# A change to a kernel

A Trainium2 kernel in Tile for eight cores. Each change is traced through the code before it is run; then its result is given, and at the end why.

## The inputs

From the reference program:

~~~python
kernel_name = 'mk_seq_postln_d1_jaxref_r4_2717a1'
~~~

The reference program's inputs, by name, type and shape, before any split over the cores:

~~~text
L0_attn_x: bfloat16 [16, 1024, 256]
L0_attn_Wq: bfloat16 [256, 256]
L0_attn_bq: bfloat16 [256]
L0_attn_Wk: bfloat16 [256, 256]
L0_attn_bk: bfloat16 [256]
L0_attn_Wv: bfloat16 [256, 256]
L0_attn_bv: bfloat16 [256]
L0_attn_Wo: bfloat16 [256, 256]
L0_attn_bo: bfloat16 [256]
L0_ffn_W1: bfloat16 [1024, 256]
L0_ffn_b1: bfloat16 [1024]
L0_ffn_W2: bfloat16 [256, 1024]
L0_ffn_b2: bfloat16 [256]
~~~

## The kernel

This version passes the check below.

~~~python
import math
import numpy as np
import ml_dtypes
import concourse.bass as bass
from concourse import mybir
BF = mybir.dt.bfloat16
F32 = mybir.dt.float32
AF = mybir.ActivationFunctionType
OP = mybir.AluOpType
AX = mybir.AxisListType
PSUM = bass.MemoryType.PSUM
B, S, D, H, HD, DFF = 2, 1024, 256, 16, 16, 1024
EPS_LN = 1e-5
EPS_Q = 1e-5
ALPHA = 1.3
VW = 32
def input_shard_spec():
    return {"L0_attn_x": (("core_a", "core_b", "hbm"), None, None)}
def _tables():
    inv = 1.0 / 10000.0 ** (np.arange(0, HD, 2, dtype=np.float32) / HD)
    fr = np.outer(np.arange(S, dtype=np.float32), inv.astype(np.float32))
    cos, sin = np.cos(fr), np.sin(fr)
    j = (np.arange(128) % HD) // 2
    sign = np.where(np.arange(128) % 2 == 0, -1.0, 1.0)
    ct = cos[:, j].T.astype(np.float32)
    st = (sin[:, j].T * sign[:, None]).astype(np.float32)
    tab = np.stack([ct.reshape(128, 2, 512), st.reshape(128, 2, 512)], axis=2)
    return np.ascontiguousarray(tab.reshape(128, 2048))
def _selectors():
    p = np.arange(128)
    r = p % 32
    sel = np.zeros((128, 8 + 256), np.float32)
    for par in range(2):
        own = (r // 16) == par
        slot = r == (16 if par == 0 else 0)
        sel[:, par * 4 + 0] = own
        sel[:, par * 4 + 1] = slot
        sel[:, par * 4 + 2] = ~slot
        for i in range(128):
            if own[i]:
                sel[i, 8 + par * 128 + (i // 32) * 32 + (16 if par == 0 else 0)] = -ALPHA / 256.0
    return sel
def kernel(tc, ins, outs):
    nc = tc.nc
    x_d = ins["L0_attn_x"]
    out_d = outs[0]
    bf = ml_dtypes.bfloat16
    idm_np = np.zeros((128, 256), np.float32)
    idm_np[:, 0:128] = np.eye(128)
    idm_np[np.arange(128) ^ 1, 128 + np.arange(128)] = 1.0
    idm_d = nc.inline_tensor(idm_np.astype(bf), name="c_idm")
    tab_d = nc.inline_tensor(_tables(), name="c_tab")
    sel_d = nc.inline_tensor(_selectors(), name="c_sel")
    import contextlib
    es = contextlib.ExitStack()
    with es:
        const = es.enter_context(tc.tile_pool(name="const", bufs=1))
        big = es.enter_context(tc.tile_pool(name="big", bufs=1))
        work = es.enter_context(tc.tile_pool(name="work", bufs=2))
        ptp = es.enter_context(tc.tile_pool(name="ptp", bufs=3))
        small = es.enter_context(tc.tile_pool(name="small", bufs=4))
        ps_s = es.enter_context(tc.tile_pool(name="ps_s", bufs=1, space=PSUM))
        ps_o = es.enter_context(tc.tile_pool(name="ps_o", bufs=1, space=PSUM))
        ps_m = es.enter_context(tc.tile_pool(name="ps_m", bufs=2, space=PSUM))
        idm = const.tile([128, 2, 128], BF, name="idm")
        nc.scalar.dma_start(out=idm[:], in_=idm_d[:, :].rearrange("p (r e) -> p r e", r=2))
        ident, swap = idm[:, 0, :], idm[:, 1, :]
        w_nat = {nm: work.tile([128, 2, D], BF, name=f"wn_{nm}", bufs=1) for nm in ("q", "k", "v", "o")}
        def load_w(eng, nm):
            eng.dma_start(out=w_nat[nm][:], in_=ins[f"L0_attn_W{nm}"][:, :].rearrange("(t p) d -> p t d", p=128))
        xs = [[big.tile([128, 4, D], BF, name=f"xs{b}{n}") for n in range(2)] for b in range(B)]
        def load_x(eng, b, n):
            eng.dma_start(out=xs[b][n][:], in_=x_d[b, n * 512:(n + 1) * 512, :].rearrange("(t p) d -> p t d", p=128))
        tab = [const.tile([128, 2, 512], F32, name=f"tab{n}") for n in range(2)]
        bcol = const.tile([128, 3, 2], BF, name="bcol")
        sel = const.tile([128, 8 + 256], F32, name="sel")
        load_w(nc.sync, "k")
        load_x(nc.sync, 0, 0)
        load_w(nc.scalar, "q")
        nc.scalar.dma_start(out=tab[0][:], in_=tab_d[:, 0:1024].rearrange("p (r s) -> p r s", r=2))
        for i, nm in ((0, "q"), (1, "k")):
            nc.gpsimd.dma_start(out=bcol[:, i, :], in_=ins[f"L0_attn_b{nm}"][:].rearrange("(m p) -> p m", p=128))
        load_x(nc.sync, 0, 1)
        nc.sync.dma_start(out=sel[:], in_=sel_d[:, :])
        nc.sync.dma_start(out=tab[1][:], in_=tab_d[:, 1024:2048].rearrange("p (r s) -> p r s", r=2))
        load_w(nc.sync, "v")
        load_w(nc.sync, "o")
        for n in range(2):
            load_x(nc.sync, 1, n)
        w1n = work.tile([128, 8, D], BF, name="w1n", bufs=1)
        nc.sync.dma_start(out=w1n[:], in_=ins["L0_ffn_W1"][:, :].rearrange("(t p) d -> p t d", p=128))
        w2n = work.tile([128, 2, DFF], BF, name="w2n", bufs=1)
        nc.sync.dma_start(out=w2n[:], in_=ins["L0_ffn_W2"][:, :].rearrange("(t p) f -> p t f", p=128))
        zeros = work.tile([128, 512], BF, name="rope0")
        nc.vector.memset(zeros[:], 0.0)
        warm = const.tile([128, 1], F32, name="warm")
        nc.vector.memset(warm[:], 0.0)
        nc.scalar.activation(out=warm[:], in_=warm[:], func=AF.Exp)
        ones_row = const.tile([1, 128], BF, name="ones_row")
        nc.gpsimd.memset(ones_row[:], 1.0)
        ones_sq = const.tile([128, 128], F32, name="ones_sq")
        nc.gpsimd.memset(ones_sq[:], 1.0)
        mhalf = const.tile([128, 2], F32, name="mhalf")
        nc.gpsimd.memset(mhalf[:], -0.5)
        V, kT, qT, xT = [], [], [], []
        for b in range(B):
            v_ = [big.tile([128, 2, H, VW], BF, name=f"V{b}{t}") for t in range(4)]
            for t in v_:
                nc.gpsimd.memset(t[:, :, :, HD + 1:VW], 0.0)
                nc.gpsimd.memset(t[:, :, :, HD:HD + 1], 1.0)
            V.append(v_)
            kT.append([[big.tile([128, 512], BF, name=f"kT{b}{g}{n}") for n in range(2)] for g in range(4)])
            qT.append([[big.tile([128, 512], BF, name=f"qT{b}{g}{n}") for n in range(2)] for g in range(4)])
            xT.append([big.tile([128, 2, 512], BF, name=f"xT{b}{n}") for n in range(2)])
        nc.gpsimd.dma_start(out=bcol[:, 2, :], in_=ins["L0_attn_bv"][:].rearrange("(m p) -> p m", p=128))
        b1c = const.tile([128, 8], BF, name="b1c")
        nc.gpsimd.dma_start(out=b1c[:], in_=ins["L0_ffn_b1"][:].rearrange("(m p) -> p m", p=128))
        rows = const.tile([1, 2, D], BF, name="rows")
        nc.gpsimd.dma_start(out=rows[:, 0, :], in_=ins["L0_attn_bo"][:].rearrange("(o d) -> o d", o=1))
        nc.gpsimd.dma_start(out=rows[:, 1, :], in_=ins["L0_ffn_b2"][:].rearrange("(o d) -> o d", o=1))
        def msb():
            return ps_m.tile([128, 512], F32, name="ms")
        def msbf(shape):
            return ps_m.tile(shape, BF, name="ms")
        def pro():
            turn[0] ^= 1
            return ps_s.tile([128, 3 - turn[0], 512], F32, name=f"sc{turn[0]}")
        def probf():
            turn[0] ^= 1
            return ps_s.tile([128, 3 - turn[0], 1024], BF, name=f"sc{turn[0]}")
        turn = [1]
        def heat(n):
            ps = ps_o.tile([128, 512], F32, name="acc")
            for _ in range(n):
                nc.tensor.matmul(ps[:], zeros[:, 0:128], zeros[:], start=True, stop=True)
        wT = {}
        for nm in ("q", "k"):
            wT[nm] = [const.tile([128, 2, 2, 128], BF, name=f"wT_{nm}{m}") for m in range(2)]
        def prep_qk(nm, m, early=False):
            w = w_nat[nm]
            t = wT[nm][m]
            ps = probf()[:, 0, 0:512] if early else msbf([128, 512])[:]
            for r in range(2):
                for c in range(2):
                    o = (r * 2 + c) * 128
                    nc.tensor.transpose(ps[:, o:o + 128], w[:, m, c * 128:(c + 1) * 128], idm[:, r, :])
            dst = t[:].rearrange("p r c e -> p (r c e)")
            if early:
                nc.scalar.copy(out=dst, in_=ps)
            else:
                nc.vector.tensor_copy(out=dst, in_=ps)
        def prep_plain(nm, eng=None):
            w = w_nat[nm]
            t = const.tile([128, 2, D], BF, name=f"wT_{nm}")
            ps = msbf([128, 2, D])
            for c in range(2):
                for et in range(2):
                    nc.tensor.transpose(ps[:, c, et * 128:(et + 1) * 128], w[:, et, c * 128:(c + 1) * 128], ident)
            if eng is nc.scalar:
                nc.scalar.copy(out=t[:], in_=ps[:])
            else:
                nc.vector.tensor_copy(out=t[:], in_=ps[:])
            wT[nm] = t
        def xt_piece(b, n, early=False):
            ps = probf()[:, 0:2, 0:512] if early else msbf([128, 2, 512])[:]
            for c in range(2):
                for t in range(4):
                    nc.tensor.transpose(ps[:, c, t * 128:(t + 1) * 128], xs[b][n][:, t, c * 128:(c + 1) * 128], ident)
            if early:
                nc.scalar.copy(out=xT[b][n][:, 0, :], in_=ps[:, 0, :])
                nc.vector.tensor_copy(out=xT[b][n][:, 1, :], in_=ps[:, 1, :])
            else:
                nc.vector.tensor_copy(out=xT[b][n][:], in_=ps)
        bias2 = const.tile([128, 2, 2, 2], F32, name="bias2")
        def prep_bias():
            ps = msb()
            for r in range(2):
                nc.tensor.matmul(ps[:, r * 4:r * 4 + 4], idm[:, r, :], bcol[:, 0:2, :].rearrange("p i m -> p (i m)"), start=True, stop=True)
            nc.vector.tensor_copy(out=bias2[:].rearrange("p i r m -> p r i m"), in_=ps[:, 0:8].rearrange("p (r i m) -> p r i m", r=2, i=2))
        bo_bc = const.tile([128, D], F32, name="bo_bc")
        b2_bc = const.tile([128, D], F32, name="b2_bc")
        def prep_rows():
            bvb = const.tile([128, 2, 128], BF, name="bvb")
            for c in range(2):
                nc.gpsimd.tensor_copy(out=bvb[:, c, :], in_=bcol[:, 2, c:c + 1].to_broadcast([128, 128]))
            yield 2
            ps = msb()
            for c in range(2):
                nc.tensor.matmul(ps[:, 0:D], bvb[:, c, :], wT["o"][:, c, :], start=(c == 0), stop=False)
            nc.tensor.matmul(ps[:, 0:D], ones_row[:], rows[:, 0, :], start=False, stop=True)
            nc.vector.tensor_copy(out=bo_bc[:], in_=ps[:, 0:D])
            yield 1
            ps = msb()
            nc.tensor.matmul(ps[:, 0:D], ones_row[:], rows[:, 1, :], start=True, stop=True)
            nc.vector.tensor_copy(out=b2_bc[:], in_=ps[:, 0:D])
            yield 1
        comp = {}
        def proj(b, nm, m, n, early=False):
            i = 0 if nm == "q" else 1
            cp = work.tile([128, 512], BF, name=f"cp_{nm}{m}{n}", bufs=1)
            comp[(b, nm, m, n)] = cp
            ab = []
            big_ps = pro() if early is True else None
            for r in range(2):
                ps = big_ps[:, r, :] if early is True else msb()[:]
                for c in range(2):
                    nc.tensor.matmul(ps, wT[nm][m][:, r, c, :], xT[b][n][:, c, :], start=(c == 0), stop=(c == 1))
                t = work.tile([128, 512], F32, name=f"rope{r}")
                nc.vector.scalar_tensor_tensor(out=t[:], in0=ps, scalar=bias2[:, i, r, m:m + 1], in1=tab[n][:, r, :], op0=OP.add, op1=OP.mult)
                ab.append(t)
                if r == 0:
                    yield 1
            eng = nc.vector if early else nc.gpsimd
            eng.tensor_tensor(out=cp[:], in0=ab[0][:], in1=ab[1][:], op=OP.add)
            yield 1
        def k_split(b, m, par, n):
            nc.vector.tensor_scalar(out=kT[b][m * 2 + par][n][:], in0=comp[(b, "k", m, n)][:], scalar1=sel[:, par * 4:par * 4 + 1], scalar2=sel[:, par * 4 + 1:par * 4 + 2], op0=OP.mult, op1=OP.add)
        wsel = {}
        def wsel_piece(b, m):
            ks = small.tile([128, 1], F32, name="ks")
            nc.vector.tensor_reduce(out=ks[:], in_=comp[(b, "k", m, 0)][:, 0:256], axis=AX.X, op=OP.add, apply_absolute_value=True)
            w = work.tile([128, 2, 128], BF, name=f"wsel{m}", bufs=1)
            nc.vector.tensor_scalar(out=w[:].rearrange("p a e -> p (a e)"), in0=sel[:, 8:264], scalar1=ks[:], scalar2=None, op0=OP.mult)
            wsel[(b, m)] = w
        absq = {}
        def abs_piece(b, m, n):
            aq = work.tile([128, 512], BF, name=f"aq{m}{n}", bufs=1)
            cq = comp[(b, "q", m, n)]
            nc.vector.scalar_tensor_tensor(out=aq[:], in0=cq[:], scalar=-1.0, in1=cq[:], op0=OP.mult, op1=OP.max)
            absq[(b, m, n)] = aq
        def q_split(b, m, par, n, early=False):
            ps = pro()[:, 0, :] if early else msb()[:]
            nc.tensor.matmul(ps, wsel[(b, m)][:, par, :], absq[(b, m, n)][:], start=True, stop=True)
            nc.vector.scalar_tensor_tensor(out=qT[b][m * 2 + par][n][:], in0=comp[(b, "q", m, n)][:], scalar=sel[:, par * 4 + 2:par * 4 + 3], in1=ps, op0=OP.mult, op1=OP.add)
        def v_piece(b, t2):
            ps = msb()
            for u in range(2):
                t = t2 * 2 + u
                for c in range(2):
                    nc.tensor.matmul(ps[:, u * D:(u + 1) * D], xT[b][t // 4][:, c, (t % 4) * 128:(t % 4 + 1) * 128], wT["v"][:, c, :], start=(c == 0), stop=(c == 1))
            nc.vector.tensor_copy(out=V[b][t2][:, :, :, 0:HD], in_=ps[:].rearrange("p (u h d) -> p u h d", u=2, d=HD))
        w1T = const.tile([128, 2, DFF], BF, name="w1T")
        w2T = const.tile([128, 8, D], BF, name="w2T")
        qw = {}
        def quant(src, n, nm):
            s = small.tile([128, 2], F32, name="gs")
            flat = src[:].rearrange("p a b -> p (a b)")
            for hf in range(2):
                nc.vector.tensor_reduce(out=s[:, hf:hf + 1], in_=flat[:, hf * 1024:(hf + 1) * 1024], axis=AX.X, op=OP.add, apply_absolute_value=True)
                yield 1
            ps = msb()
            nc.tensor.matmul(ps[:, 0:2], ones_sq[:], s[:], start=True, stop=True)
            th = const.tile([128, 4], F32, name=f"th_{nm}")
            nc.vector.tensor_reduce(out=th[:, 2:3], in_=ps[:, 0:2], axis=AX.X, op=OP.add)
            nc.vector.tensor_scalar(out=th[:, 0:1], in0=th[:, 2:3], scalar1=0.5 / n, scalar2=0.5 * EPS_Q, op0=OP.mult, op1=OP.add)
            nc.vector.tensor_scalar(out=th[:, 1:2], in0=th[:, 0:1], scalar1=-1.0, scalar2=None, op0=OP.mult)
            yield 1
            neg = work.tile([128, 2048], BF, name="qneg", bufs=1)
            q = work.tile(list(src.shape), BF, name=f"qw_{nm}", bufs=1)
            qf = q[:].rearrange("p a b -> p (a b)")
            nc.vector.tensor_scalar(out=neg[:], in0=flat, scalar1=th[:, 1:2], scalar2=None, op0=OP.is_lt)
            yield 1
            nc.vector.tensor_scalar(out=qf, in0=flat, scalar1=th[:, 0:1], scalar2=None, op0=OP.is_gt)
            yield 1
            nc.gpsimd.tensor_tensor(out=qf, in0=qf, in1=neg[:], op=OP.subtract)
            yield 1
            qw[nm] = q
        def late_prep():
            prep_plain("o")
            yield 1
            yield from prep_rows()
            yield from quant(w1n, 1024.0 * 256.0, "w1")
            yield from quant(w2n, 1024.0 * 256.0, "w2")
            for c in range(2):
                ps = msbf([128, DFF])
                for t in range(8):
                    nc.tensor.transpose(ps[:, t * 128:(t + 1) * 128], qw["w1"][:, t, c * 128:(c + 1) * 128], ident)
                nc.vector.tensor_copy(out=w1T[:, c, :], in_=ps[:])
                yield 1
            for hf in range(2):
                ps = msbf([128, 4, D])
                for f in range(4):
                    for dt_ in range(2):
                        ft = hf * 4 + f
                        nc.tensor.transpose(ps[:, f, dt_ * 128:(dt_ + 1) * 128], qw["w2"][:, dt_, ft * 128:(ft + 1) * 128], ident)
                nc.vector.tensor_copy(out=w2T[:, hf * 4:(hf + 1) * 4, :], in_=ps[:])
                yield 1
        chunks = [(0, 0, 512), (0, 512, 512), (1, 0, 512), (1, 512, 256), (1, 768, 128), (1, 896, 128)]
        steps, ends = [], []
        flow = []
        for ci, (b, q0, nq) in enumerate(chunks):
            flow += [(ci, g, kc, j) for g in range(4) for kc in range(8 * nq // 512) for j in range(4)]
            ends.append(len(flow))
        while sum(map(len, steps)) < len(flow):
            at = sum(map(len, steps))
            steps.append(flow[at:at + (2 if len(steps) % 2 else 3)])
        nsteps = len(steps)
        ends = [next(i for i in range(nsteps) if sum(map(len, steps[:i + 1])) >= e) for e in ends]
        rden = const.tile([128, len(chunks) * 4, 16], F32, name="rden")
        o_t, pts, acc = {}, {}, {}
        def scores(i):
            us = steps[i]
            ps = ps_s.tile([128, 3 - i % 2, 512], F32, name=f"sc{i % 2}")
            for kk in range(4):
                for a, (ci, g, kc, j) in enumerate(us):
                    b, q0, nq = chunks[ci]
                    kpu = 512 // nq
                    if kk >= kpu:
                        continue
                    kt = kc * kpu + kk
                    r = slice(32 * j, 32 * j + 32)
                    nc.tensor.matmul(
                        ps[:, a, kk * nq:(kk + 1) * nq], kT[b][g][kt // 4][r, (kt % 4) * 128:(kt % 4 + 1) * 128],
                        qT[b][g][q0 // 512][r, q0 % 512:q0 % 512 + nq], start=True, stop=True)
            pt = ptp.tile([128, 3 - i % 2, 512], BF, name=f"pt{i % 2}")
            nc.scalar.activation(out=pt[:, 0:len(us), :], in_=ps[:, 0:len(us), :], func=AF.Exp, scale=0.25)
            for a, u in enumerate(us):
                pts[u] = pt[:, a, :]
        def pv(u):
            ci, g, kc, j = u
            b, q0, nq = chunks[ci]
            kpu, nqt = 512 // nq, nq // 128
            pt = pts.pop(u)
            if kc == 0 and j == 0:
                acc[(ci, g)] = (ps_o.tile([128, nqt, 4, VW], F32, name="acc"), [])
            a, st = acc[(ci, g)]
            h = (g // 2) * 8 + 2 * j + g % 2
            for kk in range(kpu):
                kt = kc * kpu + kk
                for qt in range(nqt):
                    is_st = kt == 0 and j == 0 and qt == 0
                    col = kk * nq + qt * 128
                    ins_ = nc.tensor.matmul(
                        a[:, qt, j, :], pt[:, col:col + 128], V[b][kt // 2][:, kt % 2, h, :],
                        start=is_st, stop=(kt == 7 and j == 3 and qt == nqt - 1), skip_group_check=True)
                    if is_st:
                        st.append(ins_)
                    elif kt == 0:
                        tc.add_manual_dep(ins_.ins, st[0].ins.name, mybir.DependencyInfo(mybir.DependencyClass.NoSync, mybir.DependencyReason.DATA), reason="bank start")
            if kt == 7 and j == 3:
                if g == 0:
                    o_t[ci] = work.tile([128, nqt, D], BF, name="o_t")
                r = rden[:, ci * 4 + g, 0:4 * nqt].rearrange("p (a c) -> p a c", c=4)
                nc.vector.reciprocal(out=r, in_=a[:, :, :, HD])
                ov = o_t[ci][:].rearrange("p q (m j e d) -> p q m j e d", m=2, j=4, e=2)[:, :, g // 2, :, g % 2, :]
                nc.vector.tensor_tensor(out=ov, in0=a[:, :, :, 0:HD], in1=r.unsqueeze(3).to_broadcast([128, nqt, 4, HD]), op=OP.mult)
        def rstd_of(mv, n):
            r = small.tile([128, 2], F32, name="rstd")
            nc.gpsimd.tensor_scalar(out=r[:, 0:n], in0=mv[:, 0:n, 1], scalar1=EPS_LN, scalar2=None, op0=OP.add)
            nc.gpsimd.tensor_tensor(out=r[:, 0:n], in0=r[:, 0:n], in1=mhalf[:, 0:n], op=OP.pow)
            return r
        def tail(ci, last=False):
            b, q0, nq = chunks[ci]
            nqt = nq // 128
            pairs = [list(range(a, min(a + 2, nqt))) for a in range(0, nqt, 2)]
            o = o_t[ci]
            x_ = xs[b][q0 // 512]
            xb = work.tile([128, nqt, D], F32, name="xb", bufs=1)
            for qt in range(nqt):
                nc.gpsimd.tensor_tensor(out=xb[:, qt, :], in0=x_[:, q0 % 512 // 128 + qt, :], in1=bo_bc[:], op=OP.add)
            def transposed(src, nm):
                ps = msbf([128, 2, nq])
                for qt in range(nqt):
                    for c in range(2):
                        nc.tensor.transpose(ps[:, c, qt * 128:(qt + 1) * 128], src[:, qt, c * 128:(c + 1) * 128], ident)
                t = work.tile([128, 2, nq], BF, name=nm)
                nc.vector.tensor_copy(out=t[:], in_=ps[:])
                return t
            def norm(qts, t, mv, r, dst):
                for u, qt in enumerate(qts):
                    nc.vector.tensor_scalar(out=dst[:, qt, :], in0=t[:, u, :], scalar1=mv[:, u, 0:1], scalar2=r[:, u:u + 1], op0=OP.subtract, op1=OP.mult)
            def stats(ps, res, qts):
                n = len(qts)
                t = work.tile([128, 2, D], F32, name="t1")
                nc.vector.tensor_tensor(out=t[:, 0:n, :], in0=ps[:, 0:n * D].rearrange("p (u d) -> p u d", u=n), in1=res[:, qts[0]:qts[0] + n, :], op=OP.add)
                mv = small.tile([128, 2, 2], F32, name="mv")
                for u in range(n):
                    bs = small.tile([128, 6], F32, name="bs")
                    nc.vector.bn_stats(out=bs[:], in_=t[:, u, :])
                    nc.vector.bn_aggr(out=mv[:, u, :], in_=bs[:])
                return t, mv, rstd_of(mv, n)
            oT = transposed(o, "oT")
            yield 2
            x1 = work.tile([128, nqt, D], BF, name="x1")
            xr = work.tile([128, nqt, D], F32, name="xb", bufs=1)
            pend = []
            for qts in pairs:
                ps = msb()
                for u, qt in enumerate(qts):
                    for c in range(2):
                        nc.tensor.matmul(ps[:, u * D:(u + 1) * D], oT[:, c, qt * 128:(qt + 1) * 128], wT["o"][:, c, :], start=(c == 0), stop=(c == 1))
                pend.append((qts,) + stats(ps, xb, qts))
                yield 1 + (qts is pairs[-1])
            for qts, t, mv, r in pend:
                norm(qts, t, mv, r, x1)
                for qt in qts:
                    nc.gpsimd.tensor_tensor(out=xr[:, qt, :], in0=x1[:, qt, :], in1=b2_bc[:], op=OP.add)
                yield 1 + (qts is pairs[-1])
            x1T = transposed(x1, "x1T")
            yield 2
            hT = work.tile([128, 8, nq], BF, name="hT", bufs=1)
            fpb = 512 // nq
            for f0 in range(0, 8, fpb):
                ps = msb()
                for f in range(f0, f0 + fpb):
                    o_ = (f - f0) * nq
                    for c in range(2):
                        nc.tensor.matmul(ps[:, o_:o_ + nq], w1T[:, c, f * 128:(f + 1) * 128], x1T[:, c, :], start=(c == 0), stop=(c == 1))
                for f in range(f0, f0 + fpb):
                    o_ = (f - f0) * nq
                    if last and f0 >= 4:
                        nc.scalar.activation(out=hT[:, f, :], in_=ps[:, o_:o_ + nq], func=AF.Relu, bias=b1c[:, f:f + 1])
                    else:
                        nc.vector.tensor_scalar(out=hT[:, f, :], in0=ps[:, o_:o_ + nq], scalar1=b1c[:, f:f + 1], scalar2=0.0, op0=OP.add, op1=OP.max)
                yield 1 + f0 // (8 - fpb)
            ob = work.tile([128, nqt, D], BF, name="ob")
            pend = []
            for qts in pairs:
                ps = msb()
                n = 0
                for u, qt in enumerate(qts):
                    for f in range(8):
                        nc.tensor.matmul(ps[:, u * D:(u + 1) * D], hT[:, f, qt * 128:(qt + 1) * 128], w2T[:, f, :], start=(f == 0), stop=(f == 7))
                        n += 1
                        if n % 4 == 0 and n < 8 * len(qts):
                            yield 1
                pend.append((qts,) + stats(ps, xr, qts))
                yield 1 + (qts is pairs[-1])
            for qts, t, mv, r in pend:
                norm(qts, t, mv, r, ob)
            send(ci, ob)
            yield 1
        def send(ci, ob):
            b, q0, nq = chunks[ci]
            nqt = nq // 128
            ev = work.tile([128, 8, nqt, D], BF, name="ev", bufs=1)
            with tc.collective(replica_groups=[list(range(8))], shared_outs=[ev[:]], sems=1) as cc:
                (recv,) = cc.sems
                cc.remote_dma_broadcast_einops(ev[:].rearrange("p r t d -> p r (t d)"), ob[:].rearrange("p t d -> p (t d)"), remote_sem=recv, repeat="R p f -> S p R f")
                cc.wait_inc(recv, 16, acquire=[ev[:]])
            dst = out_d[:, :, :].rearrange("(r b) s d -> b r s d", b=2)[b][:, q0:q0 + nq, :].rearrange("r (t p) d -> p r t d", p=128)
            last = ci == len(chunks) - 1
            if nqt == 1:
                for hf in range(2):
                    (nc.scalar if last and hf else nc.sync).dma_start(out=dst[:, hf * 4:(hf + 1) * 4, 0, :], in_=ev[:, hf * 4:(hf + 1) * 4, 0, :])
            else:
                for r in range(8):
                    nc.sync.dma_start(out=dst[:, r], in_=ev[:, r, :, :])
        def drain(gen):
            for _ in gen:
                pass
        es.enter_context(tc.manual_schedule(engines={mybir.EngineType.PE, mybir.EngineType.Activation, mybir.EngineType.DVE}))
        heat(10)
        prep_qk("k", 0, early=True)
        prep_qk("q", 0, early=True)
        heat(3)
        xt_piece(0, 0, early=True)
        prep_bias()
        drain(proj(0, "k", 0, 0, early=True))
        drain(proj(0, "q", 0, 0, early=True))
        k_split(0, 0, 0, 0)
        wsel_piece(0, 0)
        abs_piece(0, 0, 0)
        q_split(0, 0, 0, 0, early=True)
        def rest0():
            b = 0
            prep_plain("v", nc.vector)
            xt_piece(b, 1)
            yield 0
            v_piece(b, 0)
            yield 1
            yield from proj(b, "k", 0, 1, early=2)
            v_piece(b, 1)
            yield 1
            k_split(b, 0, 0, 1)
            v_piece(b, 2)
            yield 1
            q_split(b, 0, 1, 0)
            k_split(b, 0, 1, 0)
            k_split(b, 0, 1, 1)
            yield 1
            v_piece(b, 3)
            yield 1
            prep_qk("k", 1)
            yield 1
            prep_qk("q", 1)
            yield 1
            yield from proj(b, "k", 1, 0)
            yield from proj(b, "q", 1, 0)
            wsel_piece(b, 1)
            yield from proj(b, "k", 1, 1)
            abs_piece(b, 1, 0)
            k_split(b, 1, 0, 0)
            k_split(b, 1, 1, 0)
            yield 2
            q_split(b, 1, 0, 0)
            yield 1
            q_split(b, 1, 1, 0)
            k_split(b, 1, 0, 1)
            k_split(b, 1, 1, 1)
            yield 1
            yield from proj(b, "q", 0, 1)
            yield from proj(b, "q", 1, 1)
            abs_piece(b, 0, 1)
            yield 1
            q_split(b, 0, 0, 1)
            abs_piece(b, 1, 1)
            yield 1
            q_split(b, 0, 1, 1)
            yield 1
            q_split(b, 1, 0, 1)
            yield 1
            q_split(b, 1, 1, 1)
            yield 1
        def batch(b):
            for n in range(2):
                xt_piece(b, n)
                yield 2
            for m in range(2):
                yield from proj(b, "k", m, 0)
                yield from proj(b, "k", m, 1)
                wsel_piece(b, m)
                yield from proj(b, "q", m, 0)
                k_split(b, m, 0, 0)
                k_split(b, m, 1, 0)
                yield from proj(b, "q", m, 1)
                k_split(b, m, 0, 1)
                k_split(b, m, 1, 1)
                abs_piece(b, m, 0)
                if m == 0:
                    for t2 in range(2):
                        v_piece(b, t2)
                        yield 1
                abs_piece(b, m, 1)
                if m == 0:
                    for t2 in range(2):
                        v_piece(b, t2 + 2)
                        yield 1
                else:
                    yield 2
                for n in range(2):
                    for par in range(2):
                        q_split(b, m, par, n)
                        yield 1
        todo = [(0, rest0), (0, late_prep), (0, lambda: batch(1))]
        todo += [(ends[c] + 3, lambda c=c: tail(c)) for c in range(len(chunks) - 1)]
        active = []
        def fill(i):
            while len(active) < 2 and todo and todo[0][0] <= i:
                active.append([todo.pop(0)[1](), 0])
            for ent in list(active):
                if ent[1] > i:
                    continue
                try:
                    ent[1] = i + next(ent[0])
                    if ent[1] == i:
                        ent[1] = i + next(ent[0])
                    return
                except StopIteration:
                    active.remove(ent)
        held = []
        scores(0)
        for i in range(nsteps):
            if i + 1 < nsteps:
                scores(i + 1)
            if i > 0:
                us = held + steps[i - 1]
                held = []
                for n, u in enumerate(us):
                    if u[2] == 0 and u[3] == 0 and n > 0:
                        held = us[n:]
                        break
                    pv(u)
            fill(i)
        for u in held + steps[-1]:
            pv(u)
        i = nsteps
        while todo or active:
            fill(i)
            i += 1
        drain(tail(len(chunks) - 1, last=True))
~~~

## The check

Each version is built for the chip and then run in the instruction-level simulator with its race detector on. The run must end, and the outputs must be finite and agree with the reference within bounds. A version can fail by a data race, a semaphore race, a deadlock, NaN or inf, wrong values, a read of memory that it has not written, or a refusal by the build. The simulator fills memory that was never written with NaN and refuses most reads of bytes that still belong to an earlier tile. Tile gives a tile its slot at its first write; tiles of one tag take their slots in the order in which the code first writes them, while other ready work may be reordered; a deadlock over slots is found when the kernel is built.

## Change 1, to the kernel above

~~~diff
--- before.py
+++ after.py
@@ -14,6 +14,7 @@
 EPS_Q = 1e-5
 ALPHA = 1.3
 VW = 32
+RATE = 0.82
 def input_shard_spec():
     return {"L0_attn_x": (("core_a", "core_b", "hbm"), None, None)}
 def _tables():
@@ -87,10 +88,11 @@
         load_w(nc.sync, "o")
         for n in range(2):
             load_x(nc.sync, 1, n)
-        w1n = work.tile([128, 8, D], BF, name="w1n", bufs=1)
-        nc.sync.dma_start(out=w1n[:], in_=ins["L0_ffn_W1"][:, :].rearrange("(t p) d -> p t d", p=128))
-        w2n = work.tile([128, 2, DFF], BF, name="w2n", bufs=1)
-        nc.sync.dma_start(out=w2n[:], in_=ins["L0_ffn_W2"][:, :].rearrange("(t p) f -> p t f", p=128))
+        ffw = work.tile([128, 4, 2048], BF, name="ev", bufs=1)
+        w1n = ffw[:, 0, :].rearrange("p (t d) -> p t d", d=D)
+        w2n = ffw[:, 1, :].rearrange("p (t d) -> p t d", d=DFF)
+        nc.sync.dma_start(out=w1n, in_=ins["L0_ffn_W1"][:, :].rearrange("(t p) d -> p t d", p=128))
+        nc.sync.dma_start(out=w2n, in_=ins["L0_ffn_W2"][:, :].rearrange("(t p) f -> p t f", p=128))
         zeros = work.tile([128, 512], BF, name="rope0")
         nc.vector.memset(zeros[:], 0.0)
         warm = const.tile([128, 1], F32, name="warm")
@@ -224,7 +226,7 @@
             wsel[(b, m)] = w
         absq = {}
         def abs_piece(b, m, n):
-            aq = work.tile([128, 512], BF, name=f"aq{m}{n}", bufs=1)
+            aq = work.tile([128, 512], BF, name=f"aq{n}", bufs=1)
             cq = comp[(b, "q", m, n)]
             nc.vector.scalar_tensor_tensor(out=aq[:], in0=cq[:], scalar=-1.0, in1=cq[:], op0=OP.mult, op1=OP.max)
             absq[(b, m, n)] = aq
@@ -244,7 +246,7 @@
         qw = {}
         def quant(src, n, nm):
             s = small.tile([128, 2], F32, name="gs")
-            flat = src[:].rearrange("p a b -> p (a b)")
+            flat = ffw[:, src, :]
             for hf in range(2):
                 nc.vector.tensor_reduce(out=s[:, hf:hf + 1], in_=flat[:, hf * 1024:(hf + 1) * 1024], axis=AX.X, op=OP.add, apply_absolute_value=True)
                 yield 1
@@ -255,22 +257,21 @@
             nc.vector.tensor_scalar(out=th[:, 0:1], in0=th[:, 2:3], scalar1=0.5 / n, scalar2=0.5 * EPS_Q, op0=OP.mult, op1=OP.add)
             nc.vector.tensor_scalar(out=th[:, 1:2], in0=th[:, 0:1], scalar1=-1.0, scalar2=None, op0=OP.mult)
             yield 1
-            neg = work.tile([128, 2048], BF, name="qneg", bufs=1)
-            q = work.tile(list(src.shape), BF, name=f"qw_{nm}", bufs=1)
-            qf = q[:].rearrange("p a b -> p (a b)")
-            nc.vector.tensor_scalar(out=neg[:], in0=flat, scalar1=th[:, 1:2], scalar2=None, op0=OP.is_lt)
+            neg = ffw[:, 2, :]
+            qf = ffw[:, 3 - 3 * src, :]
+            nc.vector.tensor_scalar(out=neg, in0=flat, scalar1=th[:, 1:2], scalar2=None, op0=OP.is_lt)
             yield 1
             nc.vector.tensor_scalar(out=qf, in0=flat, scalar1=th[:, 0:1], scalar2=None, op0=OP.is_gt)
             yield 1
-            nc.gpsimd.tensor_tensor(out=qf, in0=qf, in1=neg[:], op=OP.subtract)
-            yield 1
-            qw[nm] = q
+            nc.gpsimd.tensor_tensor(out=qf, in0=qf, in1=neg, op=OP.subtract)
+            yield 1
+            qw[nm] = qf.rearrange("p (t d) -> p t d", d=D if src == 0 else DFF)
         def late_prep():
             prep_plain("o")
             yield 1
             yield from prep_rows()
-            yield from quant(w1n, 1024.0 * 256.0, "w1")
-            yield from quant(w2n, 1024.0 * 256.0, "w2")
+            yield from quant(0, 1024.0 * 256.0, "w1")
+            yield from quant(1, 1024.0 * 256.0, "w2")
             for c in range(2):
                 ps = msbf([128, DFF])
                 for t in range(8):
@@ -285,7 +286,7 @@
                         nc.tensor.transpose(ps[:, f, dt_ * 128:(dt_ + 1) * 128], qw["w2"][:, dt_, ft * 128:(ft + 1) * 128], ident)
                 nc.vector.tensor_copy(out=w2T[:, hf * 4:(hf + 1) * 4, :], in_=ps[:])
                 yield 1
-        chunks = [(0, 0, 512), (0, 512, 512), (1, 0, 512), (1, 512, 256), (1, 768, 128), (1, 896, 128)]
+        chunks = [(0, 0, 512), (0, 512, 512), (1, 0, 256), (1, 256, 256), (1, 512, 256), (1, 768, 128), (1, 896, 128)]
         steps, ends = [], []
         flow = []
         for ci, (b, q0, nq) in enumerate(chunks):
@@ -296,7 +297,8 @@
             steps.append(flow[at:at + (2 if len(steps) % 2 else 3)])
         nsteps = len(steps)
         ends = [next(i for i in range(nsteps) if sum(map(len, steps[:i + 1])) >= e) for e in ends]
-        rden = const.tile([128, len(chunks) * 4, 16], F32, name="rden")
+        rden = const.tile([128, B * S // 128 * H], F32, name="rden")
+        rbase = [sum(c[2] for c in chunks[:ci]) // 128 * H for ci in range(len(chunks))]
         o_t, pts, acc = {}, {}, {}
         def scores(i):
             us = steps[i]
@@ -340,12 +342,13 @@
             if kt == 7 and j == 3:
                 if g == 0:
                     o_t[ci] = work.tile([128, nqt, D], BF, name="o_t")
-                r = rden[:, ci * 4 + g, 0:4 * nqt].rearrange("p (a c) -> p a c", c=4)
+                r0 = rbase[ci] + g * 4 * nqt
+                r = rden[:, r0:r0 + 4 * nqt].rearrange("p (a c) -> p a c", c=4)
                 nc.vector.reciprocal(out=r, in_=a[:, :, :, HD])
                 ov = o_t[ci][:].rearrange("p q (m j e d) -> p q m j e d", m=2, j=4, e=2)[:, :, g // 2, :, g % 2, :]
                 nc.vector.tensor_tensor(out=ov, in0=a[:, :, :, 0:HD], in1=r.unsqueeze(3).to_broadcast([128, nqt, 4, HD]), op=OP.mult)
         def rstd_of(mv, n):
-            r = small.tile([128, 2], F32, name="rstd")
+            r = small.tile([128, 2], F32, name="rstd", bufs=6)
             nc.gpsimd.tensor_scalar(out=r[:, 0:n], in0=mv[:, 0:n, 1], scalar1=EPS_LN, scalar2=None, op0=OP.add)
             nc.gpsimd.tensor_tensor(out=r[:, 0:n], in0=r[:, 0:n], in1=mhalf[:, 0:n], op=OP.pow)
             return r
@@ -355,7 +358,7 @@
             pairs = [list(range(a, min(a + 2, nqt))) for a in range(0, nqt, 2)]
             o = o_t[ci]
             x_ = xs[b][q0 // 512]
-            xb = work.tile([128, nqt, D], F32, name="xb", bufs=1)
+            xb = work.tile([128, nqt, D], F32, name=f"xb{ci % 2}", bufs=1)
             for qt in range(nqt):
                 nc.gpsimd.tensor_tensor(out=xb[:, qt, :], in0=x_[:, q0 % 512 // 128 + qt, :], in1=bo_bc[:], op=OP.add)
             def transposed(src, nm):
@@ -371,9 +374,9 @@
                     nc.vector.tensor_scalar(out=dst[:, qt, :], in0=t[:, u, :], scalar1=mv[:, u, 0:1], scalar2=r[:, u:u + 1], op0=OP.subtract, op1=OP.mult)
             def stats(ps, res, qts):
                 n = len(qts)
-                t = work.tile([128, 2, D], F32, name="t1")
+                t = work.tile([128, 2, D], F32, name=f"t1{ci % 2}")
                 nc.vector.tensor_tensor(out=t[:, 0:n, :], in0=ps[:, 0:n * D].rearrange("p (u d) -> p u d", u=n), in1=res[:, qts[0]:qts[0] + n, :], op=OP.add)
-                mv = small.tile([128, 2, 2], F32, name="mv")
+                mv = small.tile([128, 2, 2], F32, name="mv", bufs=6)
                 for u in range(n):
                     bs = small.tile([128, 6], F32, name="bs")
                     nc.vector.bn_stats(out=bs[:], in_=t[:, u, :])
@@ -382,7 +385,7 @@
             oT = transposed(o, "oT")
             yield 2
             x1 = work.tile([128, nqt, D], BF, name="x1")
-            xr = work.tile([128, nqt, D], F32, name="xb", bufs=1)
+            xr = work.tile([128, nqt, D], F32, name=f"xb{ci % 2}", bufs=1)
             pend = []
             for qts in pairs:
                 ps = msb()
@@ -398,7 +401,7 @@
                 yield 1 + (qts is pairs[-1])
             x1T = transposed(x1, "x1T")
             yield 2
-            hT = work.tile([128, 8, nq], BF, name="hT", bufs=1)
+            hT = work.tile([128, 8, nq], BF, name=f"hT{ci % 2}", bufs=1)
             fpb = 512 // nq
             for f0 in range(0, 8, fpb):
                 ps = msb()
@@ -433,7 +436,7 @@
         def send(ci, ob):
             b, q0, nq = chunks[ci]
             nqt = nq // 128
-            ev = work.tile([128, 8, nqt, D], BF, name="ev", bufs=1)
+            ev = work.tile([128, 8, nqt, D], BF, name="ev" if nq > 128 else "evs", bufs=1 if nq > 128 else 2)
             with tc.collective(replica_groups=[list(range(8))], shared_outs=[ev[:]], sems=1) as cc:
                 (recv,) = cc.sems
                 cc.remote_dma_broadcast_einops(ev[:].rearrange("p r t d -> p r (t d)"), ob[:].rearrange("p t d -> p (t d)"), remote_sem=recv, repeat="R p f -> S p R f")
@@ -545,9 +548,14 @@
         todo = [(0, rest0), (0, late_prep), (0, lambda: batch(1))]
         todo += [(ends[c] + 3, lambda c=c: tail(c)) for c in range(len(chunks) - 1)]
         active = []
+        credit = [0.0]
+        count = {}
         def fill(i):
             while len(active) < 2 and todo and todo[0][0] <= i:
                 active.append([todo.pop(0)[1](), 0])
+            credit[0] = min(credit[0] + (1.0 if i < 24 or i >= nsteps - 14 else RATE), 2.0)
+            if credit[0] < 1.0:
+                return
             for ent in list(active):
                 if ent[1] > i:
                     continue
@@ -555,27 +563,31 @@
                     ent[1] = i + next(ent[0])
                     if ent[1] == i:
                         ent[1] = i + next(ent[0])
+                    credit[0] -= 1.0
+                    count[id(ent[0])] = count.get(id(ent[0]), 0) + 1
                     return
                 except StopIteration:
+                    print("DONE", i, count[id(ent[0])], len(todo))
                     active.remove(ent)
-        held = []
+        queue, done = [], []
         scores(0)
         for i in range(nsteps):
             if i + 1 < nsteps:
                 scores(i + 1)
             if i > 0:
-                us = held + steps[i - 1]
-                held = []
-                for n, u in enumerate(us):
-                    if u[2] == 0 and u[3] == 0 and n > 0:
-                        held = us[n:]
+                queue += [(i - 1, u) for u in steps[i - 1]]
+                while queue:
+                    at, u = queue[0]
+                    if u[2] == 0 and u[3] == 0 and i < at + 3 and any(v[1] != u[1] or v[0] != u[0] for _, v in done[-1:]):
                         break
+                    queue.pop(0)
+                    done.append((at, u))
                     pv(u)
             fill(i)
-        for u in held + steps[-1]:
+        for u in [u for _, u in queue] + steps[-1]:
             pv(u)
+        todo.append((0, lambda: tail(len(chunks) - 1, last=True)))
         i = nsteps
         while todo or active:
             fill(i)
             i += 1
-        drain(tail(len(chunks) - 1, last=True))
~~~

### Trace

1. The hunks in order.
 - `RATE = 0.82`: a constant for `fill`.
 - `ffw`, tag "ev", [128,4,2048] bf16: replaces w1n and w2n, with two sync DMAs into rows 0 and 1.
 - `aq{m}{n}` becomes `aq{n}`: four one-slot tags become two.
 - `quant`: source, `neg` and `qf` are now rows of ffw.
 - `chunks`: seven, with (1,0,512) cut into two of 256.
 - `rden`: flat [128,256] fp32 with `rbase`.
 - `rstd` and `mv` get bufs=6; `xb`, `t1` and `hT` are tagged by `ci % 2`.
 - `send`: "evs" with two slots for nq=128.
 - `fill`: credit, count, print. PV loop: a queue with a hold. The last tail goes through `todo`.

2. Rows of ffw. quant(0) reads row 0, with neg row 2 and `3 - 3*0` = row 3. quant(1) reads row 1, with neg row 2 and row 0. Does row 0 still matter when w2's result lands there? `yield from quant(0, ...)` ends first, and w1's transposes read row 3. Row 2's rewrite comes after the subtract that reads it, a WAR on one tile that Tile tracks. Views: row 3 as [128,8,256], row 0 as [128,2,1024], which suit `[:, t, c*128...]` and `[:, dt_, ft*128...]`. Each row is written before it is read.

3. Tag "ev". ffw takes 4·2048·2 = 16384 B, and a 512 chunk's ev 8·4·256·2 = 16384 B. The one slot passes to send(0) after w2's transposes. late_prep precedes batch in `active`, and tail(0) needs one of those two removed, so those readers are traced before send(0). Its acquire waits for the release.

4. SBUF total, 32-byte padding, per partition.
 - const: idm 512, tab 8192, sel 1056, ones 256+512, rows 1024, wT 4096+2048, bo/b2 2048, bvb 512, w1T/w2T 8192, rden 1024, small ones 224: 29696.
 - big: 8192+16384·3+8192 = 65536.
 - work: wn 4096, ev 16384, rope 8192, cp 8192, wsel 1024, aq 2048, o_t 4096, xb 8192, t1 8192, oT/x1/x1T 12288, hT 16384, ob 4096, evs 8192: 101376.
 - ptp: 9216+6144 = 15360.
 - small: ks, gs and bs 128 each, rstd and mv 192 each: 768.

 Sum 212736. The Trainium skill's SBUF page puts usable space at about 208 KiB (224 active less 16 of descriptor scratch), 212992 B. It fits, thin. PSUM stays 3+2+1+2 = 8 banks.

5. rden indices. Per chunk 16·nqt floats: rbase 0, 64, 128, 160, 192, 224, 240; the last chunk ends at 240+3·4+4 = 256. In bounds, no overlap.

6. Shared aq tag. In rest0, `q_split(b, 0, 0, 1)`, then `abs_piece(b, 1, 1)`, a yield, then `q_split(b, 0, 1, 1)`, which still reads the (0,1) tile. So the new aq1's first write, on DVE, waits for a matmul traced later. Is that a cycle? It depends on what PE has before that matmul, with PE, ACT and DVE in manual order.

7. Which trip? rest0 advances once per i: v_piece(0) at 0, prep_qk at 7 and 8, proj k10/q10 at 9–12, k11 at 13–14, abs(1,0) at 15 with yield 2 (late_prep takes 16), q_splits at 17 and 18, proj q at 19–22, abs(0,1) at 23. Credit is 0 then; at 24 it is 0.82 (return), at 25 1.64: q_split(0,0,1) and abs(1,1). At 26 it is 1.46: q_split(0,1,1).

8. PE work between. At i=26, scores(27) is issued, then steps[25] = units 63 and 64 is queued. pv(63) closes group 1; its reciprocal and multiply sit on DVE behind abs. Unit 64 starts group 2 and would need the single acc slot, held by those DVE operations: that would close the cycle. But `i < at + 3` gives 26 < 28, so it breaks. PE then reaches the matmul: its "ms" tiles were drained by DVE work before abs, and pv(63) and scores(27) need only ACT results, earlier DVE writes and the early GpSimd memsets of V. The matmul runs, aq1 is released and DVE resumes. The held start closes this.

9. Other aq uses: abs(0,1,0) at 15 follows q_split(0,1,0) at 5. In batch both abs of an m precede its q_splits, and m=1 comes after all of m=0's. No crossing.

10. Hold against pt slots. A start at step `at` is held till i=at+3, where scores(at+4) comes before pv. Same-parity tiles alive: at, at+2, at+4, three against bufs=3; at-2 is already drained. For unit 32: at=12, steps 12, 14, 16. A 128 chunk's groups of 8 units span at least three steps, so the next start is queued later. Enough.

11. Does throttling leave reads before writes? Steps hold 2.5 units on average: chunk 1 starts at step 51, chunk 2 (unit 256) at step 102. rest0's last q_split is at 28. Later fills number about 0.92+0.82(i−29). late_prep has 19 left, batch 31: 50 fills end near i=89, or about 93 with yield-2 gaps. scores(102) is issued at 101, so kT, qT and V of batch 1 exist.

12. o_t has two slots: o_t[c+2]'s first write must follow tail(c)'s transposes, or DVE and PE would block. Group-0 ends: chunk 2 unit 271 (pv about 109), chunk 3 unit 335 (135), chunk 4 unit 399 (160), chunk 5 unit 455 (183), chunk 6 unit 487 (195). Tail lengths are 23, 23, 13, 13, 13, 9 fills. First pieces, counted as if the tails ran one after another: tail(0) by about 93; tail(1) after 73 fills, about 117–125; tail(2) after 96, about 145; tail(3) after 109, about 162; tail(4) at 181. All are ahead, the tightest by about ten steps.

13. Two tails at once. Only consecutive ci are active and the elder goes first, so parity tags xb, t1 and hT never meet. oT, x1, x1T and ob have two slots. mv and rstd: each tail holds at most two across `pend`, four against six. xr's first write follows all stats reading xb. Nothing left open.

14. The end. The queue's units and `steps[-1]` are issued, then tail(6) is appended; fill beyond nsteps gains a full credit per call, so the loop ends. `count` is set before any StopIteration. The new operands are SBUF views on DVE, GpSimd and PE; GpSimd touches no PSUM.

15. Weighing. The riskiest access is aq1's rewrite at i=25, closed by `i < at + 3` holding unit 64; next the thin spare of SBUF. No fault is found; the version is expected to pass, with the build's slot check and space limit as the residual risk.

Verdict before the run: it passes the check (chance of passing: 80 in 100).

### Result

The version passed the check.

## Why change 1 passed

A near version deadlocked:

~~~text
concourse.bass_interp.DeadlockException: Deadlock detected!
Tile t1_2884 (needed by I-2885, InstTensorTensor from kernel.py::376) is waiting for a slot of tag 't1' (without tag= or offset=, a tile's tag is its name) of pool 'work' (bufs=2); all of that tag's slots are held by t1_2725, t1_2850.
Tile acc_2981 (needed by I-2982, InstMatmult from kernel.py::334) is waiting for a slot of tag 'acc' (without tag= or offset=, a tile's tag is its name) of pool 'ps_o' (bufs=1); all of that tag's slots are held by acc_2792.
If the tiles on a line above must be live at the same time, raise bufs= for their tag or give some of them another tag.
[cut]
~~~

From that version to this one (the hunks that bear on the fault; 8 others are left out):

~~~diff
--- before.py
+++ after.py
@@ -373,7 +375,7 @@
             def stats(ps, res, qts):
                 n = len(qts)
-                t = work.tile([128, 2, D], F32, name="t1")
+                t = work.tile([128, 2, D], F32, name=f"t1{ci % 2}")
                 nc.vector.tensor_tensor(out=t[:, 0:n, :], in0=ps[:, 0:n * D].rearrange("p (u d) -> p u d", u=n), in1=res[:, qts[0]:qts[0] + n, :], op=OP.add)
-                mv = small.tile([128, 2, 2], F32, name="mv")
+                mv = small.tile([128, 2, 2], F32, name="mv", bufs=6)
                 for u in range(n):
                     bs = small.tile([128, 6], F32, name="bs")
~~~

The place most likely to break is `t1` while two tails interleave. `stats` fills a `t1`, and the tile stays live in `pend` until `norm`, one or more yields later. A 512 chunk has two pairs, so one tail can hold both slots. In the version that passed, with RATE, the 50 pieces of preparation left after rest0 last to about i=89; the near version's pacing is not printed. tail(0)'s 23 then run to about 117, while tail(1) may start from 105 on (102 + 3), in the elder's yield-2 gaps.

The near version uses one tag, `name="t1"`, with two slots. Its message says t1_2884 waits while t1_2725 and t1_2850 hold both. The stalled add is on the vector engine, in manual order, so the `norm` that would free a slot likely stands behind it. acc_2981 waits for acc_2792, likely because the reciprocal and multiply that drain it are also behind that add.

Here `name=f"t1{ci % 2}"` gives neighbouring tails two slots each, and a tail needs no more than two at once. The rule, from code and message: an in-order engine must not need a slot freed only by its own later instruction.

The first kernel also had one `t1`. Its unthrottled `fill` likely kept tails nearly apart: tail(0) ends near 105, when tail(1) may begin.

On a chip. No chip run of this version is shown, and a pass in the simulator leaves that open.

The trace in hindsight. Step 13 decided it: "Only consecutive ci are active and the elder goes first, so parity tags xb, t1 and hT never meet". It closes the risk the near version's message shows, though briefly, and step 15 ranks aq1 as riskiest instead. Recounted: space 212736 B, a thin fit; `rden` ends at 256; unit 64 held since 26 < 28; 50 fills by 89; tail lengths 23, 23, 13, 13, 13, 9. The pass settles the slot-order doubts of steps 6 to 12 and the build's space check. Step 11's "about 93" and step 12's ranges are estimates; their margins absorb the slack.

To carry over. When filler generators are slowed so that two tails overlap on an in-order engine, count the tiles each tail holds across its yields, and check that both tails together fit the slots of every shared tag.
